# A change to a kernel

A Trainium2 kernel in Tile for eight cores. Each change is traced through the code before it is run; then its result is given, and at the end why.

## The inputs

From the reference program:

~~~python
kernel_name = 'mk_adj_resnorm_d2_adj_r2_045291'
_drawn_inputs = setup_float32
def setup_float32(seed: int=0):
    np.random.seed(seed)
    _w = jnp.asarray
    def _rec_inputs():
        import jax
        import jax.numpy as jnp
        _gk = jax.random.key(0)
        x = -8.776e-05 + 1 * jax.random.normal(jax.random.fold_in(_gk, 1), (10000, 128), jnp.float32)
        _a = jax.random.bernoulli(jax.random.fold_in(_gk, 2), 0.0002, (10000, 10000))
        _a = jnp.logical_or(_a, jnp.eye(10000, dtype=bool))
        _af = _a.astype(jnp.float32)
        _af = _af * jax.random.uniform(jax.random.fold_in(_gk, 3), (10000, 10000), jnp.float32, 0.05, 1)
        adj = _af
        return (x, adj)
    x, adj = _rec_inputs()
    def _L0_gnn_setup():
        import jax, jax.numpy as jnp
        import numpy as np
        N_USER = 10000
        N_ITEM = 10000
        HID = 128
        key = jax.random.key(0)
        k1, k2, k3, k4, k5, k6, k7 = jax.random.split(key, 7)
        scale = 1.0 / np.sqrt(HID)
        return {'user_feat': jax.random.normal(k1, (N_USER, HID), dtype=jnp.float32), 'item_feat': jax.random.normal(k2, (N_ITEM, HID), dtype=jnp.float32), 'adj': jax.random.uniform(k3, (N_USER, N_ITEM), dtype=jnp.float32), 'W_item': jax.random.uniform(k4, (HID, HID), dtype=jnp.float32, minval=-scale, maxval=scale), 'b_item': jax.random.uniform(k5, (HID,), dtype=jnp.float32, minval=-scale, maxval=scale), 'W_user': jax.random.uniform(k6, (HID, HID), dtype=jnp.float32, minval=-scale, maxval=scale), 'b_user': jax.random.uniform(k7, (HID,), dtype=jnp.float32, minval=-scale, maxval=scale)}
    _L0_gnn_all = _L0_gnn_setup()
    _L0_gnn_in = {k: v for k, v in _L0_gnn_all.items() if k in ('item_feat', 'W_item', 'b_item', 'W_user', 'b_user')}
    del _L0_gnn_all
    def _L1_gnn_setup():
        import jax, jax.numpy as jnp
        import numpy as np
        N = 4096
        F_IN = 128
        F_OUT = 128
        key = jax.random.key(0)
        k1, k2, k3 = jax.random.split(key, 3)
        H = jax.random.normal(k1, (N, F_IN), dtype=jnp.float32)
        A_tilde = jax.random.uniform(k2, (N, N), dtype=jnp.float32)
        limit = np.sqrt(6.0 / (F_IN + F_OUT)).astype(np.float32)
        W = jax.random.uniform(k3, (F_IN, F_OUT), dtype=jnp.float32, minval=-limit, maxval=limit)
        return {'H': H, 'A_tilde': A_tilde, 'W': W}
    _L1_gnn_all = _L1_gnn_setup()
    _L1_gnn_in = {k: v for k, v in _L1_gnn_all.items() if k in ('W',)}
    del _L1_gnn_all
    return {'x': x, 'adj': adj, 'L0_gnn_item_feat': _L0_gnn_in['item_feat'], 'L0_gnn_W_item': _L0_gnn_in['W_item'], 'L0_gnn_b_item': _L0_gnn_in['b_item'], 'L0_gnn_W_user': _L0_gnn_in['W_user'], 'L0_gnn_b_user': _L0_gnn_in['b_user'], 'L1_gnn_W': _L1_gnn_in['W']}
def setup_float32(seed=0):
    import zlib
    import numpy as np
    out = dict(_drawn_inputs(seed))
    spreads = {}
    factors = {}
    for name, (base, spread) in spreads.items():
        noise = np.random.default_rng([zlib.crc32(name.encode()), seed]).standard_normal(out[name].shape)
        drawn = base * np.exp(spread * noise) if base else spread * noise
        out[name] = jnp.asarray(drawn.astype(out[name].dtype))
    for name, factor in factors.items():
        out[name] = (out[name] * factor).astype(out[name].dtype)
    return out
def setup_inputs():
    return {k: jnp.asarray(v).astype(jnp.bfloat16) for k, v in setup_float32(0).items()}
~~~

## The kernel

This version passes the check below.

~~~python
import heapq
import concourse.bass as bass
from concourse import mybir
from concourse.masks import make_identity
BF, F32, U32 = mybir.dt.bfloat16, mybir.dt.float32, mybir.dt.uint32
ACTF = mybir.ActivationFunctionType
ALU = mybir.AluOpType
NT = 10
SLOTS = 42
DEPTH = 3
GROUPS = [list(range(8))]
def input_shard_spec():
    rows = (("core_a", "core_b", "hbm"), None)
    return {"x": rows, "adj": rows}
ORDER = (9, 0, 1, 2, 3, 4, 5, 6, 7, 8)
RELOAD = ((9, 5), (0, 5))
TILES = ORDER + tuple(t for t, _ in RELOAD)
HALVED = (1, 2, 3)
def _plan(slots=SLOTS, t0=8.7, f_end=16.9, a1=24.7, dt=7.75, mm=0.0664, y_lag=7.2, dvt=0.605):
    mms = lambda p: 8 if p < 9 else 7
    seq = [(i, p, h) for i in range(NT) for h in ((1, 2) if i in HALVED else (0,)) for p in range(10)]
    for i, (t, first) in enumerate(RELOAD):
        seq += [(NT + i, p, 0) for p in ORDER[first:]]
    dropped = {(t, p) for t, first in RELOAD for p in ORDER[first:]}
    nload = NT + len(RELOAD)
    arr = [t0, a1, a1 + dt + 1.0] + [None] * (nload - 3)
    clock = {"pe": 0.0, "dve": 0.0}
    tdone, have, l1end, y = {}, {}, [None] * NT, [None] * NT
    nfree, freed = slots, []
    ti = 0
    l1 = [0, 0]
    tr_at, w_at, chain = {}, {}, {}
    done2, order = set(), []
    while len(done2) < 100:
        eng = "pe" if clock["pe"] <= clock["dve"] else "dve"
        now = clock[eng]
        cands = []
        if eng == "dve":
            for t, (k, at) in chain.items():
                cands.append((at, 0, ("c", t, k)))
            if ti < len(seq):
                i, p, h = seq[ti]
                if arr[i] is not None and (h == 2 or nfree > 0 or freed):
                    at = arr[i] - (dt / 2 if h == 1 else 0)
                    if h != 2 and nfree == 0:
                        at = max(at, freed[0])
                    cands.append((at, 1, ("T", i, p, h)))
        else:
            for t, at in tr_at.items():
                cands.append((at, 0, ("tr", t)))
            for t, at in w_at.items():
                cands.append((at, 0, ("w", t)))
            i, p = l1
            t = ORDER[i] if i < NT else None
            if (t, p) in tdone:
                f = 0 if i else t0 + (f_end - t0) * (p + 1) / 10 + 2.2
                cands.append((max(f, tdone[t, p]), 1, ("l1", t, p)))
            best = None
            for t in ORDER:
                if l1end[t] is None:
                    continue
                for p in ORDER:
                    if (t, p) not in done2 and y[p] is not None and (t, p) in have:
                        k = (max(y[p], have[t, p], now), 2, ("l2", t, p))
                        if best is None or k[0] < best[0]:
                            best = k
            if best:
                cands.append(best)
        live = [c for c in cands if c[0] <= now + 1e-6]
        if not live:
            other = clock["dve" if eng == "pe" else "pe"]
            clock[eng] = min([c[0] for c in cands] + [max(other, now) + 0.05])
            continue
        _, _, op = min(live, key=lambda c: (c[1], c[0]))
        order.append(op)
        kind, t = op[0], op[1]
        if kind == "T":
            i, p, h = op[1:]
            t = TILES[i]
            if h != 2:
                if nfree > 0:
                    nfree -= 1
                else:
                    heapq.heappop(freed)
            clock[eng] = now + (0.34 if h else 0.74 if t == 9 else dvt)
            if h != 1:
                tdone[t, p] = have[t, p] = clock[eng] + 0.1
                if p == 9 and i + 3 < nload:
                    arr[i + 3] = max(arr[i + 2] + dt + 0.73, clock[eng] + 1.8 + dt)
            ti += 1
        elif kind == "c":
            if op[2] == 0:
                clock[eng] = now + (0.73 if t in ORDER[:3] else 1.05)
                chain[t] = (1, clock[eng] + 0.65)
            else:
                del chain[t]
                clock[eng] = now + 0.53
                y[t] = now + 0.53 + y_lag + (0.6 if t == ORDER[0] else 0)
        elif kind == "tr":
            del tr_at[t]
            if t not in ORDER[:3]:
                clock["dve"] = max(clock["dve"], now) + 0.26
            clock[eng] = now + 0.07
            w_at[t] = now + 0.5
        elif kind == "w":
            del w_at[t]
            clock[eng] = now + 0.27
            chain[t] = (0, now + 0.27 + 0.35)
        elif kind == "l1":
            clock[eng] = now + mms(op[2]) * mm
            if op[1:] in dropped:
                del have[op[1:]]
                heapq.heappush(freed, clock[eng] + 0.2)
            l1[1] += 1
            if op[2] == 9:
                l1[:] = [l1[0] + 1, 0]
                l1end[t] = clock[eng]
                tr_at[t] = clock[eng] + 0.45
        else:
            clock[eng] = now + mms(op[2]) * mm
            done2.add(op[1:])
            heapq.heappush(freed, clock[eng] + 0.2)
    cutoff = next(i for i, op in enumerate(order) if op[0] == "l2" and op[2] == ORDER[-1])
    rest = [op for op in order[cutoff:] if op[0] == "l2"]
    assert len(rest) == len(order) - cutoff
    rem = {}
    for op in rest:
        rem.setdefault(op[1], []).append(op)
    tiles, mixed = sorted(rem, key=lambda t: (len(rem[t]), t)), []
    if NT - 1 in tiles[-3:]:
        tiles.remove(NT - 1)
        tiles.insert(NT - 4, NT - 1)
    for k, t in enumerate(tiles):
        due = round((k + 1) * (len(rest) - 4) / len(tiles))
        while len(mixed) + len(rem[t]) < due:
            fillers = [u for u in tiles[k + 1:] if len(rem[u]) > 1]
            if not fillers:
                break
            busy = (k - 1) % 3 if k and mixed[-1][1] == tiles[k - 1] else -1
            filler = max(fillers, key=lambda u: (tiles.index(u) % 3 != busy, len(rem[u])))
            mixed.append(rem[filler].pop(0))
        mixed += rem[t]
    return order[:cutoff] + mixed
def _kts(p):
    if p < 9:
        return [(2 * h + cc, par, 4 * h + 2 * cc + par, 38 * h + 4 * p + 2 * cc + par)
                for h in range(2) for cc in range(2) for par in range(2)]
    return [(0, 0, 0, 36), (0, 1, 1, 37), (1, 0, 2, 74), (1, 1, 3, 75), (2, 0, 4, 76), (2, 1, 5, 77)]
def kernel(tc, ins, outs):
    nc = tc.nc
    x, adj, feat = ins["x"], ins["adj"], ins["L0_gnn_item_feat"]
    out = outs[0]
    order = _plan()
    with (
        tc.sbuf_pool(name="const", bufs=1) as cp,
        tc.sbuf_pool(name="raw", bufs=3) as rp,
        tc.sbuf_pool(name="pieces", bufs=SLOTS) as pp,
        tc.sbuf_pool(name="small", bufs=3) as sp,
        tc.psum_pool(name="acc2", bufs=1) as ps2,
        tc.psum_pool(name="acc1", bufs=2) as ps1,
        tc.psum_pool(name="epi", bufs=1) as pse,
        tc.psum_pool(name="epo", bufs=2) as pso,
    ):
        ident = cp.tile([128, 128], BF, name="ident")
        make_identity(nc, ident[:])
        zero = cp.tile([128, 512], BF, name="zero")
        nc.vector.memset(zero[:], 0.0)
        eps = cp.tile([128, 1], F32, name="eps")
        nc.vector.memset(eps[:], 1e-5)
        warm = cp.tile([128, 1], F32, name="warm")
        nc.scalar.activation(out=warm[:], in_=eps[:], func=ACTF.Sqrt)
        one_row = cp.tile([1, 128], BF, name="one_row")
        nc.vector.memset(one_row[:], 1.0)
        b_rows = cp.tile([1, 2, 128], BF, name="b_rows")
        biases = cp.tile([128, 2, 128], BF, name="biases")
        wi_n = cp.tile([128, 128], BF, name="wi_n")
        wu_n = cp.tile([128, 128], BF, name="wu_n")
        w1 = cp.tile([128, 128], BF, name="w1")
        xs = cp.tile([128, NT, 128], BF, name="xs")
        def load_params():
            g = nc.gpsimd
            g.memset(fleft[:], 0.0)
            g.memset(xs[96:128, 9, :], 0.0)
            for dst, src in short_x_parts():
                g.dma_start(out=dst, in_=src)
            g.dma_start(out=fleft[0::8, 0:128],
                        in_=bass.AP(feat, 1248 * 128, [[1250 * 128, 8], [128, 2], [1, 128]]))
            g.dma_start(out=fleft[0::8, 128:129], in_=ones16[:])
            g.memset(feats[:, :, 128:129], 1.0)
            nc.scalar.dma_start(out=b_rows[:, 0, :], in_=bass.AP(ins["L0_gnn_b_item"], 0, [[0, 1], [1, 128]]))
            nc.scalar.dma_start(out=b_rows[:, 1, :], in_=bass.AP(ins["L0_gnn_b_user"], 0, [[0, 1], [1, 128]]))
            nc.scalar.dma_start(out=wi_n[:], in_=ins["L0_gnn_W_item"][:, :])
            nc.scalar.dma_start(out=wu_n[:], in_=ins["L0_gnn_W_user"][:, :])
        def x_parts(lo, hi):
            for s in range(8):
                h, q = divmod(s, 4)
                yield (xs[16 * s:16 * s + 16, lo:hi, :],
                       bass.AP(x, (38 * h + 4 * lo + q) * 128, [[76 * 128, 16], [4 * 128, hi - lo], [1, 128]]))
        def short_x_parts():
            for s in range(6):
                row, step = (38 * (s // 2) + 36 + s % 2, 76) if s < 4 else (1216 + s - 4, 2)
                yield xs[16 * s:16 * s + 16, 9, :], bass.AP(x, row * 128, [[step * 128, 16], [1, 128]])
            yield xs[96:98, 9, :], x[1248:1250, :]
        feats = cp.tile([128, 78, 129], BF, name="feats")
        fleft = cp.tile([128, 129], BF, name="fleft")
        yt = [cp.tile([128, 8 if t < 9 else 6, 128], BF, name=f"yt{t}") for t in range(NT)]
        yleft = cp.tile([128, 128], BF, name="yleft")
        nc.gpsimd.memset(yleft[:], 0.0)
        ones16 = cp.tile([16, 1], BF, name="ones16")
        nc.vector.memset(ones16[:], 1.0)
        def after(op, gate):
            tc.add_manual_dep(op.ins, gate.ins.name,
                              mybir.DependencyInfo(mybir.DependencyClass.Sync, mybir.DependencyReason.DATA),
                              reason="placed by hand")
        bulk, held = [], {}
        def bulk_load(out, in_):
            d = nc.sync.dma_start(out=out, in_=in_)
            size = out.shape[0] * out.shape[1]
            ahead = size
            for prev, n in reversed(bulk):
                ahead += n
                if ahead > DEPTH * 128 * 2500:
                    after(d, prev)
                    held["by"] = prev
                    break
            bulk.append((d, size))
            return d
        def late_parts():
            yield from x_parts(1, 9)
            yield w1[:], ins["L1_gnn_W"][:, :]
        gates, late = {}, late_parts()
        def load(i):
            t = TILES[i]
            raw = rp.tile([128, 4, 2500], BF, name="raw")
            for q in range(4):
                if t < 9 or q < 2:
                    row, step = 4 * t + q, 38
                elif q == 2:
                    row, step = 1216, 1
                else:
                    nc.vector.memset(raw[:, 3, :].bitcast(U32), 0)
                    for a in range(4):
                        nc.gpsimd.dma_start(out=raw[32 * a:32 * a + 2, 3, :],
                                          in_=bass.AP(adj, 1248 * 10000 + 2500 * a, [[10000, 2], [1, 2500]]))
                    continue
                src = bass.AP(adj, row * 10000, [[2500, 4], [step * 10000, 32], [1, 2500]])
                gates[i, q] = bulk_load(raw[:, q, :], src)
                if i >= 1:
                    part = next(late, None)
                    if part is not None:
                        d = nc.sync.dma_start(out=part[0], in_=part[1])
                        if "by" in held:
                            after(d, held["by"])
            return raw
        def load_feats():
            st = rp.tile([128, 78, 128], BF, name="raw")
            later = []
            for n, (lo, hi) in enumerate(((0, 8), (38, 46), (8, 16), (46, 54), (16, 24), (54, 62),
                                          (24, 32), (62, 70), (32, 38), (70, 76))):
                src = bass.AP(feat, lo * 128, [[1250 * 128, 8], [76 * 128, 16], [1, (hi - lo) * 128]])
                bulk_load(st[:, lo:hi, :].rearrange("p s k -> p (s k)"), src)
                if n < 6:
                    nc.scalar.copy(out=feats[:, lo:hi, 0:128], in_=st[:, lo:hi, :])
                else:
                    later.append((lo, hi))
            src = bass.AP(feat, 1216 * 128, [[1250 * 128, 8], [2 * 128, 16], [1, 2 * 128]])
            nc.sync.dma_start(out=st[:, 76:78, :].rearrange("p s k -> p (s k)"), in_=src)
            later.append((76, 78))
            return [(feats[:, lo:hi, 0:128], st[:, lo:hi, :]) for lo, hi in later]
        pieces, lefts = {}, {}
        def transposes(t, p, raw, part):
            rw = raw[:].rearrange("p q n -> p (q n)").bitcast(U32)
            rq = rw.rearrange("p (qh x) -> p qh x", qh=8)
            body = rq[:, :, 0:608].rearrange("p qh (d hc cc) -> p hc cc qh d", d=16, hc=2)
            def put(dst, c, n, src):
                o = dst[:].rearrange("p c m two -> p (c m two)").bitcast(U32).rearrange("p (c m) -> p c m", m=128)[:, c:c + n]
                if t < 9:
                    lo, hi = ((0, 4), (0, 2), (2, 4))[part]
                    nc.vector.transpose(out=o.rearrange("p c (hb q d) -> p c q d hb", hb=2, q=4)[:, :, lo:hi],
                                        in_=src(2 * lo, 2 * hi))
                else:
                    nc.vector.transpose(out=o[:, :, 0:64].rearrange("p c (hb q d) -> p c q d hb", hb=2, q=2), in_=src(0, 4))
                    nc.vector.transpose(out=o[:, :, 64:96].rearrange("p c (hb d) -> p c d hb", hb=2), in_=src(4, 6))
                    nc.vector.transpose(out=o[:, :, 96:128], in_=src(6, 8))
            if part != 2:
                pieces[t, p] = pp.tile([128, 4, 128, 2], BF, name="pc")
            pc = pieces[t, p]
            if p < 9:
                put(pc, 0, 4, lambda a, b: body[:, :, 2 * p:2 * p + 2, a:b])
                return
            put(pc, 0, 2, lambda a, b: body[:, :, 18, a:b])
            put(pc, 2, 1, lambda a, b: rq[:, a:b, 608:624])
            if part != 1:
                lsrc = raw[:].rearrange("p q (h x) -> p (q h) x", h=2)[:, :, 1248:1250].unsqueeze(3).broadcast_to([128, 8, 2, 8])
                ldst = pc[:, 3, 0:64, :].rearrange("p a b -> p (a b)")
                if t < 9:
                    nc.vector.transpose(out=ldst.rearrange("p (hb q d) -> p q d hb", hb=2, q=4), in_=lsrc)
                else:
                    nc.vector.transpose(out=ldst[:, 0:64].rearrange("p (hb q d) -> p q d hb", hb=2, q=2), in_=lsrc[:, 0:4])
                    nc.vector.transpose(out=ldst[:, 64:96].rearrange("p (hb d) -> p d hb", hb=2), in_=lsrc[:, 4:6])
                    nc.vector.transpose(out=ldst[:, 96:128], in_=lsrc[:, 6:8])
        finish = {}
        for op in order:
            if op[0] == "l2":
                finish.pop(op[1], None)
                finish[op[1]] = True
        place = {t: divmod(k, 3)[::-1] for k, t in enumerate(finish)}
        def acc2_of(t, n=128):
            bank, col = place[t]
            return acc2[bank][:, 128 * col:128 * col + n]
        acc2 = [ps2.tile([128, 512], F32, name=f"acc2_{b}") for b in range(3)]
        x1d = cp.tile([128, NT, 128], F32, name="x1d")
        deg = cp.tile([128, NT, 2], F32, name="deg")
        uts = cp.tile([128, 7, 128], BF, name="uts")
        w3 = cp.tile([128, 3, 128], BF, name="w3")
        acc1, zt, xts, os_, chains = {}, {}, {}, {}, {}
        with tc.collective(replica_groups=GROUPS, shared_outs=[y[:] for y in yt] + [yleft[:]], sems=11) as cc:
            def mm1(t, p):
                if p == 0:
                    acc1[t] = ps1.tile([128, 129], F32, name="acc1")
                kts = _kts(p)
                for n, (c, par, _, f) in enumerate(kts):
                    nc.tensor.matmul(acc1[t][:], lhsT=pieces[t, p][:, c, :, par], rhs=feats[:, f, :],
                                     start=(p == 0 and n == 0), stop=False)
                if p == 9:
                    left = pieces[t, 9][:, 3, 0:64, :].rearrange("p a b -> p (a b)")
                    nc.tensor.matmul(acc1[t][:], lhsT=left, rhs=fleft[:], start=False, stop=True)
            def epi1_transpose(t):
                a = acc1[t]
                zb = sp.tile([128, 128], BF, name="zb")
                nc.scalar.copy(out=zb[:], in_=a[:, 0:128])
                rs = deg[:, t, 0:1]
                nc.scalar.copy(out=rs, in_=a[:, 128:129])
                bb = sp.tile([128, 128], BF if t in xts else F32, name="bb" if t in xts else "ubb")
                if t in xts:
                    nc.scalar.activation(out=bb[:], in_=biases[:, 0, :], func=ACTF.Copy, scale=rs)
                else:
                    nc.vector.scalar_tensor_tensor(out=bb[:], in0=biases[:, 0, :], scalar=rs, in1=uts[:, t - 2, :],
                                                   op0=ALU.mult, op1=ALU.add)
                ztp = pse.tile([128, 128], BF, name="ztp")
                nc.tensor.transpose(ztp[:], zb[:], ident[:])
                z = sp.tile([128, 128], BF, name="zt")
                nc.scalar.copy(out=z[:], in_=ztp[:])
                nc.scalar.activation(out=deg[:, t, 1:2], in_=rs, func=ACTF.Copy, scale=1e-5)
                zt[t] = (z, bb)
            def epi1_user(t):
                xtp = pse.tile([128, 128], BF, name="ztp")
                nc.tensor.transpose(xtp[:], xs[:, t, :], ident[:])
                xt = sp.tile([128, 128], BF, name="xt")
                nc.scalar.copy(out=xt[:], in_=xtp[:])
                xts[t] = xt[:]
            def users():
                tp = pse.tile([128, 7, 128], BF, name="ztp")
                for k in range(7):
                    nc.tensor.transpose(tp[:, k, :], xs[:, k + 2, :], ident[:])
                yield
                xt = cp.tile([128, 7, 128], BF, name="xt8")
                nc.scalar.copy(out=xt[:], in_=tp[:])
                yield
                os8 = [pso.tile([128, 4, 128], F32, name="o") for _ in range(2)]
                for k in range(7):
                    o = os8[k // 4][:, k % 4]
                    nc.tensor.matmul(o, lhsT=ident[:], rhs=biases[:, 1, :], start=True, stop=False)
                    nc.tensor.matmul(o, lhsT=xt[:, k, :], rhs=w3[:, 1, :], start=False, stop=True)
                yield
                for k in range(2):
                    nc.scalar.copy(out=uts[:, 4 * k:4 * k + 4 - k], in_=os8[k][:, 0:4 - k])
                yield
            def epi1_rest(t):
                z, bb = zt[t]
                n = 128 if t < 9 else 98
                o = pso.tile([128, 128], F32, name="o")
                if t in xts:
                    nc.tensor.matmul(o[:], lhsT=ident[:], rhs=biases[:, 1, :], start=True, stop=False)
                    nc.tensor.matmul(o[:], lhsT=xts[t], rhs=w3[:, 1, :], start=False, stop=False)
                    nc.tensor.matmul(o[:], lhsT=ident[:], rhs=bb[:], start=False, stop=False)
                nc.tensor.matmul(o[:], lhsT=z[:], rhs=w3[:, 0, :], start=t not in xts, stop=True)
                os_[t] = (o, n)
            def chain(t):
                o, n = os_[t]
                if t not in xts:
                    h = sp.tile([128, 128], F32, name="h")
                    nc.vector.tensor_tensor(out=h[:n], in0=o[:n], in1=zt[t][1][:n], op=ALU.add)
                    o = h
                v = sp.tile([128, 128], F32, name="v")
                nc.vector.scalar_tensor_tensor(out=v[:n], in0=o[:n], scalar=0.0, in1=xs[:n, t, :], op0=ALU.max, op1=ALU.add)
                st = sp.tile([128, nc.vector.BN_STATS_DIM], F32, name="st")
                nc.vector.bn_stats(out=st[:n], in_=v[:n])
                mv = sp.tile([128, nc.vector.BN_AGGR_DIM], F32, name="mv")
                nc.vector.bn_aggr(out=mv[:n], in_=st[:n])
                sd = sp.tile([128, 1], F32, name="sd")
                nc.scalar.activation(out=sd[:n], in_=mv[:n, 1:2], func=ACTF.Sqrt, scale=deg[:n, t, 0:1], bias=deg[:n, t, 1:2])
                yield
                r2 = sp.tile([128, 2], F32, name="r2")
                nc.vector.reciprocal(out=r2[:n, 0:1], in_=sd[:n])
                yb = cp.tile([128, 128], BF, name="send", bufs=4)
                nc.vector.tensor_scalar(out=yb[:n], in0=v[:n], scalar1=mv[:n, 0:1], scalar2=r2[:n, 0:1],
                                        op0=ALU.subtract, op1=ALU.mult)
                nc.vector.tensor_tensor(out=r2[:n, 1:2], in0=r2[:n, 0:1], in1=deg[:n, t, 0:1], op=ALU.mult)
                ns = 8 if t < 9 else 6
                inc = cc.remote_dma_broadcast_einops(
                    yt[t][:], yb[0:16 * ns], remote_sem=cc.sems[t],
                    repeat="R (s d) k -> S (R d) s k", sizes=dict(s=ns, d=16))
                cc.wait_inc(cc.sems[t], inc, acquire=[yt[t][:]])
                if t == 9:
                    inc = cc.remote_dma_broadcast_einops(
                        yleft[0::8], yb[96:98], remote_sem=cc.sems[10], repeat="R p k -> S (R p) k")
                    cc.wait_inc(cc.sems[10], inc, acquire=[yleft[:]])
                nc.gpsimd.tensor_scalar(out=x1d[:n, t, :], in0=v[:n], scalar1=mv[:n, 0:1], scalar2=r2[:n, 1:2],
                                        op0=ALU.subtract, op1=ALU.mult)
                yield
            def mm2(t, p):
                n = 128 if t < 9 else 98
                a = acc2_of(t, n)
                for c, par, ys, _ in _kts(p):
                    nc.tensor.matmul(a, lhsT=yt[p][:, ys, :], rhs=pieces[t, p][:, c, 0:n, par],
                                     start=False, stop=False, skip_group_check=True)
                if p == 9:
                    left = pieces[t, 9][:, 3, 0:64, :].rearrange("p a b -> p (a b)")
                    nc.tensor.matmul(a, lhsT=yleft[:], rhs=left[:, 0:n], start=False, stop=True, skip_group_check=True)
            def warm_up(n, gate=None):
                for i in range(n):
                    m = nc.tensor.matmul(acc2[i % 3][:], lhsT=zero[:, 0:128], rhs=zero[:], start=False, stop=False, skip_group_check=True)
                    if gate is not None and i == 0:
                        after(m, gate)
            def w_transposes():
                tp = pse.tile([128, 3, 128], BF, name="ztp")
                for i, src in enumerate((wi_n[:], wu_n[:], xs[:, ORDER[0], :])):
                    nc.tensor.transpose(tp[:, i, :], src, ident[:])
                nc.vector.tensor_copy(out=w3[:], in_=tp[:])
                for i in range(2):
                    o = pso.tile([128, 128], F32, name="o")
                    nc.tensor.matmul(o[:], lhsT=one_row[:], rhs=b_rows[:, i, :], start=True, stop=True)
                    nc.vector.tensor_copy(out=biases[:, i, :], in_=o[:])
                xts[ORDER[0]] = w3[:, 2, :]
            raws = {}
            def transpose_op(i, p, part):
                transposes(TILES[i], p, raws[i], part)
                if p == 9 and part != 1 and i + 3 < NT + len(RELOAD):
                    raws[i + 3] = load(i + 3)
            left2 = {t: 10 for t in range(NT)}
            us = users()
            last_send = max(i for i, op in enumerate(order) if op[0] == "c")
            with tc.manual_schedule(engines={mybir.EngineType.PE, mybir.EngineType.DVE, mybir.EngineType.SP}):
                raws[0] = load(0)
                load_params()
                feat_copies = load_feats()
                raws[1] = load(1)
                for dst, src in x_parts(0, 1):
                    after(nc.gpsimd.dma_start(out=dst, in_=src), gates[1, 0])
                raws[2] = load(2)
                for b in range(3):
                    nc.tensor.matmul(acc2[b][:], lhsT=zero[:, 0:128], rhs=zero[:], start=True, stop=False, skip_group_check=True)
                warm_up(8, gates[0, 1])
                for op in order[:last_send + 1]:
                    kind, t = op[:2]
                    if kind == "T":
                        transpose_op(*op[1:])
                        if op[1:3] == (0, 9):
                            for dst, src in feat_copies:
                                nc.vector.tensor_copy(out=dst, in_=src)
                    elif kind == "l1":
                        if t in ORDER[1:3] and op[2] == 8:
                            epi1_user(t)
                        mm1(t, op[2])
                        if op[1:] == (ORDER[0], 8):
                            w_transposes()
                    elif kind == "tr":
                        epi1_transpose(t)
                    elif kind == "w":
                        epi1_rest(t)
                        if t in ORDER[:3]:
                            warm_up((20, 0, 0)[ORDER.index(t)])
                        if t in ORDER[1:3]:
                            next(us)
                    elif kind == "c":
                        if op[2] == 0:
                            chains[t] = chain(t)
                        next(chains[t])
                        if t in ORDER[1:3] and op[2] == 0:
                            next(us)
                    else:
                        mm2(t, op[2])
                        left2[t] -= 1
        outk, pos = {}, 0
        flat = feats[:].rearrange("p s k -> p (s k)")
        for t in range(NT):
            n = 8 if t < 9 else 6
            outk[t] = flat[:, pos:pos + n * 128].rearrange("p (s k) -> p s k", k=128)
            pos += n * 128
        obs = rp.tile([128, NT, 128], BF, name="raw")
        outl = cp.tile([16, 128], BF, name="outl")
        with tc.collective(replica_groups=GROUPS, shared_outs=[feats[:], outl[:]], sems=11) as cc:
            def epi2(t):
                a2 = sp.tile([128, 128], BF, name="zb")
                nc.scalar.copy(out=a2[:], in_=acc2_of(t))
                yield
                n = 128 if t < 9 else 98
                o = pso.tile([128, 128], F32, name="o")
                nc.tensor.matmul(o[:], lhsT=a2[:], rhs=w1[:], start=True, stop=True)
                u = sp.tile([128, 128], F32, name="v")
                nc.vector.scalar_tensor_tensor(out=u[:n], in0=o[:n], scalar=0.0, in1=x1d[:n, t, :], op0=ALU.max, op1=ALU.add)
                st = sp.tile([128, nc.vector.BN_STATS_DIM], F32, name="st")
                nc.vector.bn_stats(out=st[:n], in_=u[:n])
                mv = sp.tile([128, nc.vector.BN_AGGR_DIM], F32, name="mv")
                nc.vector.bn_aggr(out=mv[:n], in_=st[:n])
                yield
                r = sp.tile([128, 2], F32, name="r2")
                nc.scalar.activation(out=r[:n, 0:1], in_=mv[:n, 1:2], func=ACTF.Sqrt, bias=deg[:n, t, 1:2])
                nc.vector.reciprocal(out=r[:n, 1:2], in_=r[:n, 0:1])
                ob = obs[:, t, :]
                nc.vector.tensor_scalar(out=ob[:n], in0=u[:n], scalar1=mv[:n, 0:1], scalar2=r[:n, 1:2],
                                        op0=ALU.subtract, op1=ALU.mult)
                ns = 8 if t < 9 else 6
                inc = cc.remote_dma_broadcast_einops(
                    outk[t], ob[0:16 * ns], remote_sem=cc.sems[t],
                    repeat="R (s d) k -> S (R d) s k", sizes=dict(s=ns, d=16))
                cc.wait_inc(cc.sems[t], inc, acquire=[outk[t]])
                if t == 9:
                    inc = cc.remote_dma_broadcast_einops(
                        outl[:], ob[96:98], remote_sem=cc.sems[10], repeat="R p k -> S (R p) k")
                    cc.wait_inc(cc.sems[10], inc, acquire=[outl[:]])
                store(t)
                yield
            def store(t):
                if t == 9:
                    nc.sync.dma_start(out=bass.AP(out, 1248 * 128, [[1250 * 128, 8], [128, 2], [1, 128]]), in_=outl[:])
                    nc.sync.dma_start(out=bass.AP(out, 1216 * 128, [[1250 * 128, 8], [2 * 128, 16], [1, 256]]),
                                      in_=outk[t][:, 4:6, :].rearrange("p s k -> p (s k)"))
                w = 4 if t < 9 else 2
                nc.sync.dma_start(out=bass.AP(out, 4 * t * 128, [[1250 * 128, 8], [38 * 128, 32], [1, w * 128]]),
                                  in_=outk[t][:, 0:2 * w, :].rearrange("p (h s) k -> p h (s k)", h=2))
            with tc.manual_schedule(engines={mybir.EngineType.PE, mybir.EngineType.DVE, mybir.EngineType.Activation}):
                active = []
                def advance():
                    for a in list(active):
                        a[1] += 1
                        if a[1] >= a[2][0]:
                            a[2].pop(0)
                            next(a[0])
                            if not a[2]:
                                active.remove(a)
                for op in order[last_send + 1:]:
                    if op[0] == "T":
                        transpose_op(*op[1:])
                        continue
                    t, p = op[1:]
                    mm2(t, p)
                    left2[t] -= 1
                    if left2[t] == 0:
                        g = epi2(t)
                        next(g)
                        advance()
                        active.append([g, 0, [1, 4]])
                    else:
                        advance()
                for a in active:
                    if len(a[2]) == 2:
                        next(a[0])
                for a in active:
                    next(a[0])
~~~

## The check

Each version is built for the chip and then run in the instruction-level simulator with its race detector on. The run must end, and the outputs must be finite and agree with the reference within bounds. A version can fail by a data race, a semaphore race, a deadlock, NaN or inf, wrong values, a read of memory that it has not written, or a refusal by the build. The simulator fills memory that was never written with NaN and refuses most reads of bytes that still belong to an earlier tile. Tile gives a tile its slot at its first write; tiles of one tag take their slots in the order in which the code first writes them, while other ready work may be reordered; a deadlock over slots is found when the kernel is built.

## Change 1, to the kernel above

~~~diff
--- before.py
+++ after.py
@@ -238,7 +238,8 @@
                 elif q == 2:
                     row, step = 1216, 1
                 else:
-                    nc.vector.memset(raw[:, 3, :].bitcast(U32), 0)
+                    if i < NT:
+                        nc.vector.memset(raw[:, 3, :].bitcast(U32), 0)
                     for a in range(4):
                         nc.gpsimd.dma_start(out=raw[32 * a:32 * a + 2, 3, :],
                                           in_=bass.AP(adj, 1248 * 10000 + 2500 * a, [[10000, 2], [1, 2500]]))
~~~

### Trace

1. The diff has a single hunk, in `load(i)`. The VectorE memset `nc.vector.memset(raw[:, 3, :].bitcast(U32), 0)` now runs only when `i < NT`, that is i < 10. It touches quarter q=3 of a `raw` tile (tag `raw`, pool `raw`, bufs=3) of shape [128, 4, 2500] BF. The four GpSimd DMAs after it are unchanged. No semaphore, PSUM bank or shape changes.

2. Which loads reach the branch? `TILES = ORDER + tuple(t for t, _ in RELOAD)` is (9, 0, 1, 2, 3, 4, 5, 6, 7, 8, 9, 0). The `else` needs t == 9 and q == 3, so i=0 and i=10. For i=0 the memset stays. For a middle trip, i=5, t=4 and the bulk DMA fills q=3. For i=10 the memset is gone. For i=11, t=0 and the bulk DMA fills q=3 again. The only altered load is i=10.

3. Is `load(10)` really executed? `if p == 9 and part != 1 and i + 3 < NT + len(RELOAD)` at i=7 gives 10 < 12, so `raws[10] = load(10)`. Yes.

4. What does `load(10)` write? For q=0, 1 the source `[[2500, 4], [step * 10000, 32], [1, 2500]]` covers 4*32 = 128 partitions. For q=2, row 1216, step 1, again 128. For q=3 the DMAs write `raw[32 * a:32 * a + 2, 3, :]` for a=0..3: partitions 0, 1, 32, 33, 64, 65, 96, 97. The other 120 partitions of q=3, 5000 bytes each, get no write from this tile.

5. What lies in those bytes? The tag has three slots; the users in code order are raw0, the `st` of `load_feats`, raw1, raw2, and so on to raw9. The tile of i=10 therefore takes a slot that an earlier tile used. Its bytes there are an earlier tile's finite adjacency values, not the fill NaN, but they were never written as part of tile i=10.

6. Does anything read them? `seq += [(NT + i, p, 0) for p in ORDER[first:]]` with first=5 gives p = 4, 5, 6, 7, 8 for i=10, part 0. All have p < 9, so `put(pc, 0, 4, lambda a, b: body[:, :, 2 * p:2 * p + 2, a:b])` runs. With t == 9, `put` issues three transposes, the last with `in_=src(6, 8)`. The axis qh has 8 halves over 4 quarters, so qh 6:8 is q=3. The first axis of `body` is all 128 partitions. At p=4 this VectorE instruction reads all 128 partitions of q=3, the 120 unwritten ones included. No line between the load and this transpose writes them.

7. Would the values matter? The transposes work on 32x32 blocks, so partition r of a block lands at column 96 + r of `o[:, :, 96:128]`. Rows 0 and 1 hold real data and give columns 96 and 97; stale rows 2 to 31 give columns 98 to 127. The reloaded pieces serve layer 2, where `n = 128 if t < 9 else 98` and `rhs=pieces[t, p][:, c, 0:n, par]` stops at column 97. Layer 1 for tile 9 uses the i=0 pieces, with the memset in place, since the reload is only planned after the layer 1 use dropped them. The output would thus remain right on the numbers; wrong values and NaN are not the symptom.

8. Is the read tolerated because its results go unused? The check refuses most reads of bytes that still belong to an earlier tile, and here the read is made by the VectorE transpose itself, whatever later consumes its output. That completes the suspicion of step 6: the instruction fails where it runs.

9. Does removing the memset also remove an ordering? It stood before the four GpSimd DMAs into the same bytes, a write after write. Without it the DMAs still write a new tile in a reused slot, and Tile orders them behind the earlier tile's readers through the slot release. The transpose depends on the DMAs through the bytes it shares with them. No race and no cycle appears, and the instruction that remains is legal.

10. Forecast: the transpose of the reloaded tile 9 at p=4 is certain to read 120 partitions of q=3 that only an earlier tile wrote. It comes before any output check, and no competing fault was found. The expected failure is a stale read.

Verdict before the run: it reads memory that it has not written, or goes out of bounds (chance of passing: 5 in 100).

### Result

The version read memory that it had not written, or went out of bounds.

~~~text
concourse.bass_interp.WorkerFailure: Worker process crashed during simulation: 1 (exit code 1), 2 (exit code 1), 3 (exit code 1), 4 (exit code 1), 5 (exit code 1), 6 (exit code 1), 7 (exit code 1), 8 (exit code 1)
Worker 1 raised RuntimeError: Attempt to read data for sbuf tensor raw_1660 (id: 196) accessed memory that's potentially conflicting with
- raw_1107 (line 234, id: 133)
(The other workers' errors are in this exception's `raised`, and on stderr.)
~~~

## Why change 1 failed

Another version passed the same check. Against the failing version:

~~~diff
--- before.py
+++ after.py
@@ -238,9 +238,12 @@
                 elif q == 2:
                     row, step = 1216, 1
                 else:
-                    if i < NT:
+                    if i == 0:
                         nc.vector.memset(raw[:, 3, :].bitcast(U32), 0)
                     for a in range(4):
+                        if i:
+                            bulk_load(raw[32 * a + 2:32 * a + 32, 3, :],
+                                      bass.AP(adj, 2500 * a, [[10000, 30], [1, 2500]]))
                         nc.gpsimd.dma_start(out=raw[32 * a:32 * a + 2, 3, :],
                                           in_=bass.AP(adj, 1248 * 10000 + 2500 * a, [[10000, 2], [1, 2500]]))
                     continue
~~~

For i=10, `TILES[10]` is 9, so q=3 takes the `else` branch, and `if i < NT:` (10 < 10) skips the memset. The four GpSimd DMAs then write only `raw[32 * a:32 * a + 2, 3, :]`, which is 8 partitions. The other 120 partitions of q=3 keep what an earlier `raw` tile left in the reused slot.

RELOAD entry `(9, 5)` plans pieces 4 to 8 of that tile. The transpose with `in_=src(6, 8)` reads q=3 on all 128 partitions, so it reads bytes that still belong to the earlier tile. The check refuses such a read, and the message shows the refusal. The reader raw_1660 is likely the i=10 tile and raw_1107 likely i=7's, whose completion triggers `load(10)`; the message does not give trips.

The original protected the read with its unconditional memset. In the repair, `if i:` with `bulk_load(raw[32 * a + 2:32 * a + 32, 3, :], ...)` writes 4 x 30 = 120 partitions from adj rows 0 to 29, so every byte has a writer. Those rows are filler for unused lanes: this satisfies the check without altering any result.

By the code only the checker objects: partitions 2 to 31 of each block land in columns 98 to 127, and `rhs=pieces[t, p][:, c, 0:n, par]` stops at n=98. Not run on a chip.

The trace in hindsight. The forecast was right. Step 6 decided it: reload pieces 4 to 8 with `in_=src(6, 8)` read the 120 partitions that step 4 counted as unwritten. Recounted: ORDER[5:] is 4 to 8, 4 x 2 partitions are written, 2500 BF is 5000 bytes. Step 7's claim that layer 1 has used tile 9's pieces before the reload holds: 100 earlier pieces in 42 slots need 58 frees, at most 10 come from drops, and any layer 2 use waits for tile 9's layer 1. The result settles step 8's question: the read is refused although its results go unused. It does not say which trip left the stale bytes.

To carry over. When a clearing write is made conditional on the trip, find the trips that skip it and list which partitions the remaining DMAs write into the reused slot. Compare that with the whole span each later transpose reads, even where the resulting columns are never used.
